# A change to a kernel

A Trainium2 kernel in raw Bass. Each change is traced through the code before it is run; then its result is given, and at the end why.

## The inputs

From the reference program:

~~~python
kernel_name = 'mk_metaformer_d1_conv_nhwc256_r4_3808c6'
~~~

The reference program's inputs, by name, type and shape:

~~~text
x: float32 [4, 32, 32, 64]
L0_conv_ln_g: float32 [64]
L0_conv_ln_b: float32 [64]
L0_conv_in_proj_w: float32 [256, 64]
L0_conv_conv_w: float32 [128, 4]
L0_conv_conv_b: float32 [128]
L0_conv_x_proj_w: float32 [36, 128]
L0_conv_dt_proj_w: float32 [128, 4]
L0_conv_dt_proj_b: float32 [128]
L0_conv_A_log: float32 [128, 16]
L0_conv_D: float32 [128]
L0_conv_out_proj_w: float32 [64, 128]
L0_conv_proj_w: float32 [64, 64]
L0_conv_proj_b: float32 [64]
L0_conv_skip_scale: float32 [1]
L0_ffn_gate_w: float32 [64, 8]
L0_ffn_gate_b: float32 [8]
L0_ffn_w1: float32 [8, 64, 256]
L0_ffn_b1: float32 [8, 256]
L0_ffn_w2: float32 [8, 256, 64]
L0_ffn_b2: float32 [8, 64]
~~~

## The kernel

This version passes the check below. Parts that the changes do not touch are left out, as marked.

~~~python
from contextlib import ExitStack
import concourse.bass as bass
from concourse import mybir
ALU = mybir.AluOpType
ACT = mybir.ActivationFunctionType
AX = mybir.AxisListType.X
F32 = mybir.dt.float32
BF16 = mybir.dt.bfloat16
I32 = mybir.dt.int32
P = 128
B, H, W, C = 4, 32, 32, 64
L = H * W
T = L // P
DI = 2 * C
N = 16
R = 4
TAPS = 4
HALF = 512
E, F = 8, 256
CAP = (B * L * 5 // 4 + E - 1) // E
ET = CAP // P
LN_C_EPS, LN_EPS = 1e-6, 1e-5
R_ONE, R_RES, R_PRB, R_ID, ROW = C, C + 1, 2 * C + 1, 2 * C + 2, 2 * C + 3
NOWHERE = 1 << 20
SENT = 16 * (T + 1)
class Chain:
    def __init__(self, eng, sem, turn, steps):
        self.eng, self.sem, self.base, self.steps, self.n = eng, sem, turn * steps, steps, 0
    def __call__(self, ins):
        self.n += 1
        assert self.n <= self.steps
        ins.then_inc(self.sem, 1)
        self.eng.wait_ge(self.sem, self.base + self.n)
    def end(self):
        assert self.n == self.steps, (self.n, self.steps)
def metaformer_layer(nc, x, ln_g, ln_b, in_proj_w, conv_w, conv_b, x_proj_w, dt_proj_w, dt_proj_b, A_log,
                     D, out_proj_w, proj_w, proj_b, skip_scale, gate_w, gate_b, w1, b1, w2, b2, out):
# ... lines 38 to 40 left out
    slots_dram = nc.dram_tensor("slots", (E * CAP, ROW), F32, kind="Internal").ap()
    with ExitStack() as ctx:
        def sb(name, shape, dt=F32):
            return ctx.enter_context(nc.sbuf_tensor(name, shape, dt))
        def sem(name):
            return ctx.enter_context(nc.semaphore(name))
        Bp = ctx.enter_context(nc.psum_tensor("Bp", [P, L], F32))
        Cp = ctx.enter_context(nc.psum_tensor("Cp", [P, L], F32))
        Yp = ctx.enter_context(nc.psum_tensor("Yp", [P, L], F32))
        M0 = ctx.enter_context(nc.psum_tensor("M0", [P, HALF], F32))
        M1 = ctx.enter_context(nc.psum_tensor("M1", [P, HALF], F32))
# ... lines 52 to 73 left out
        dtb = sb("dtb", [P, 1])
# ... lines 75 to 100 left out
        PW = sb("PW", [C + 1, C])
# ... lines 102 to 105 left out
        du = sb("du", [P, B, L])
# ... lines 107 to 115 left out
        tabs = sb("tabs", [P, L])
        trel = sb("trel", [P, L])
        te = sb("te", [P, L])
        dA = sb("dA", [P, 3, L])
        bx = sb("bx", [P, 2, L])
# ... lines 121 to 130 left out
        rows = sb("rows", [P, T, ROW])
# ... lines 132 to 136 left out
        before = sb("before", [P, E, T + 1], BF16)
# ... lines 138 to 140 left out
        def within(buf, start, *dims):
            size = 1
            for d in dims:
                size *= d
            flat = buf[:, :, :].rearrange("p a l -> p (a l)")[:, start:start + size]
            names = "abcd"[:len(dims)]
            if len(dims) == 1:
                return flat
            return flat.rearrange(f"p ({' '.join(names)}) -> p {' '.join(names)}",
                                  **{k: d for k, d in zip(names[1:], dims[1:])})
# ... lines 151 to 159 left out
        h1 = within(prod, 4 * CAP, 2, CAP)
        ye = within(dA, 0, 4, ET, C)
        yo = within(dA, 4 * ET * C, 2, ET, C)
        fin = within(dA, 2 * L, ET, C).bitcast(I32)
        x_first, x_rest = sem("x_first"), sem("x_rest")
        w_first, w_in, late_in = sem("w_first"), sem("w_in"), sem("late_in")
        pool_const, pool_init = sem("pool_const"), sem("pool_init")
        sel_done, taps_done = sem("sel_done"), sem("taps_done")
        conv_tr, conv_ev, w_fold, w_tr, w_ev, w_mm, w_ready, aneg_done, a_exp = map(
            sem, "conv_tr conv_ev w_fold w_tr w_ev w_mm w_ready aneg_done a_exp".split())
        n_sum, n_mean, n_xm, n_sq, n_var, n_rstd, n_z = map(sem, "n_sum n_mean n_xm n_sq n_var n_rstd n_z".split())
        (f_z, f_tr, f_top, f_mx, f_xcr, f_mz, f_zr, f_silu, f_gate, f_skx, f_bc, f_hi, f_rest, f_mid, f_lo, f_btr,
         f_parts, f_dt, f_am, f_ln, f_sq, f_less, f_high, f_pick, f_delta, f_du) = map(sem, (
             "f_z f_tr f_top f_mx f_xcr f_mz f_zr f_silu f_gate f_skx f_bc f_hi f_rest f_mid f_lo f_btr "
             "f_parts f_dt f_am f_ln f_sq f_less f_high f_pick f_delta f_du").split())
        s_B, s_mul, s_dA, s_scan, s_C, s_ccp, s_pD, s_pP, s_sum = map(sem, (
            "s_B s_mul s_dA s_scan s_C s_ccp s_pD s_pP s_sum").split())
        (b_yt, b_yg, b_op, b_y2, b_sum, b_xm, b_sq, b_var, b_n2, b_tr, b_n2T, b_pr, b_t1, b_sum3, b_sq3,
         b_var3, b_h3, b_tr3, b_h3T, b_gate, b_ld, b_ex, b_oh, b_pos, b_idx, b_pool, b_dve, b_dve2, b_dve3, b_sent) = map(sem, (
             "b_yt b_yg b_op b_y2 b_sum b_xm b_sq b_var b_n2 b_tr b_n2T b_pr b_t1 b_sum3 b_sq3 "
             "b_var3 b_h3 b_tr3 b_h3T b_gate b_ld b_ex b_oh b_pos b_idx b_pool b_dve b_dve2 b_dve3 b_sent").split())
        fill_done = sem("fill_done")
        e_in = [sem(f"e_in{e}") for e in range(E)]
        e_out = [sem(f"e_out{i}") for i in range(2)]
        e_zero, e_tr, e_xT, e_up, e_h0, e_h1, e_dn, e_y, e_yo, e_dve, e_diff = map(sem, (
            "e_zero e_tr e_xT e_up e_h0 e_h1 e_dn e_y e_yo e_dve e_diff").split())
        def at(buf, b):
            return buf[:, bass.ds(b, 1), :].rearrange("p b l -> p (b l)")
        def at_half(buf, b, q):
            return buf[:, bass.ds(b, 1), q * HALF:(q + 1) * HALF].rearrange("p b l -> p (b l)")
        def at_tiles(buf, b):
            return buf[:, bass.ds(b, 1), :, :].rearrange("p b t c -> p (b t) c")
        def over(col, n):
            return col.unsqueeze(2).broadcast_to([P, col.shape[1], n])
        def first(b):
            return isinstance(b, int) and b == 0
        def tiles(psum, n, k=T):
            return psum.rearrange("p (t c) -> p t c", t=k)[:, :, 0:n]
        HB = [slice(0, HALF), slice(HALF, L)]
        def bank(f, stage, q):
            if stage == "rows" or stage == "norm":
                return {"norm": (M0, M1), "rows": (M1,)}[stage][q][:, :]
            if not first(f):
                return (M1 if (stage, q) == ("conv", 0) else M0)[:, :]
            return {"conv": Yp, "gate": Cp, "step": Yp}[stage][:, HB[q]]
        def rows_psum(f):
            return bank(f, "rows", 0)[:, 0:T * 2 * N].rearrange("p (t r) -> p t r", t=T)
# ... lines 207 to 235 left out
        def _(pool):
# ... lines 237 to 256 left out
            po.iota(ids[:, :, :], pattern=[[L, B], [P, T]], base=0, channel_multiplier=1).then_inc(pool_init, 1)
            pool.wait_ge(pool_init, 4)
            pool.wait_ge(fill_done, 1)
            po.affine_select(out=ident[:, :], in_=ident[:, :], compare_op=ALU.not_equal, fill=1.0, base=0,
                             pattern=[[-1, P]], channel_multiplier=1)
# ... lines 262 to 267 left out
            for k in range(3):
                po.affine_select(out=sel1[:, :], in_=sel1[:, :], compare_op=ALU.not_equal, fill=1.0, base=-32 * k,
                                 pattern=[[-1, 2 * N]], channel_multiplier=1).then_inc(pool_const, 1)
                pool.wait_ge(pool_const, k + 1)
            po.tensor_copy(revc[:, :, :], revi[:, :, :]).then_inc(pool_const, 1)
            pool.wait_ge(pool_const, 4)
            pool.wait_ge(fill_done, 2)
            po.dma_start(slots_dram.rearrange("(k p) r -> p k r", p=P),
                         fill[:, :].unsqueeze(1).broadcast_to([P, E * ET, ROW])).then_inc(b_sent, 16)
            def rstd(link, s, var_sum, o):
                link(po.tensor_tensor(s[:, o, :], s[:, var_sum, :], invC[:, 0:T], ALU.mult))
                link(po.tensor_tensor(s[:, o + 1, :], s[:, o, :], eps5[:, :], ALU.add))
                link(po.tensor_tensor(s[:, o + 2, :], s[:, o + 1, :], mhalf[:, 0:T], ALU.pow))
            def input_norm(k, b0, b1):
                c, m = slice(b0 * T, b1 * T), (b1 - b0) * T
                z, xin = (buf[:, b0:b1].rearrange("p b t c -> p (b t) c") for buf in (fz, xs_in))
                pool.wait_ge(n_sum, k + 1)
                po.tensor_tensor(fs[:, 1, c], fs[:, 0, c], invC[:, 0:m], ALU.mult).then_inc(n_mean, 1)
                pool.wait_ge(n_mean, k + 1)
                po.tensor_tensor(z, xin, over(fs[:, 1, c], C), ALU.subtract).then_inc(n_xm, 1)
                pool.wait_ge(n_var, k + 1)
                link = Chain(pool, n_rstd, k, 3)
                link(po.tensor_tensor(fs[:, 3, c], fs[:, 2, c], in_scale[:, 0:m], ALU.mult))
                link(po.tensor_tensor(fs[:, 4, c], fs[:, 3, c], in_eps[:, 0:m], ALU.add))
                link(po.tensor_tensor(fs[:, 5, c], fs[:, 4, c], mhalf[:, 0:m], ALU.pow))
                link.end()
                if k == 1:
                    front(0, 13)
                po.tensor_tensor(z, z, over(fs[:, 5, c], C), ALU.mult).then_inc(n_z, 1)
            def scan(s, n):
                j = n // 2
                pool.wait_ge(s_ccp, 8 * s + j + 1)
                pool.wait_ge(s_scan, 16 * s + n + 1)
                if not (first(s) and j < 2):
                    pool.wait_ge(s_sum, 16 * s + n - 3)
                po.tensor_tensor(prod[:, 2 + j % 2, :], h[:, 1 + j % 2, :], csb[:, j % 2, :],
                                 ALU.mult).then_inc(s_pP, 1)
            def front(f, n):
                if n == 2:
                    if first(f):
                        pool.wait_ge(f_z, 1)
                        pool.wait_ge(w_fold, 1)
                    po.tensor_tensor(at_tiles(fz, f), at_tiles(fz, f), gskip[:, :].unsqueeze(1).broadcast_to([P, T, C]),
                                     ALU.mult)
                    pool.drain()
                    po.tensor_tensor(at_tiles(skx, f), at_tiles(fz, f), bskip[:, :].unsqueeze(1).broadcast_to([P, T, C]),
                                     ALU.add).then_inc(f_skx, 1)
                if n == 13:
                    pool.wait_ge(f_ln, f + 1)
                    po.tensor_tensor(tabs[:, :], yt_free[:, :], tabs[:, :], ALU.subtract).then_inc(f_less, 1)
                    po.tensor_tensor(trel[:, :], trel[:, :], at(du, f), ALU.add).then_inc(f_high, 1)
            def back(g, n):
                if n in (3, 8):
                    k = 0 if n == 3 else 1
                    pool.wait_ge((b_sum, b_sum3)[k], g + 1)
                    o = 10 * k
                    link = Chain(pool, b_pool, 2 * g + k, 4)
                    link(po.tensor_tensor(bs[:, o + 1, :], bs[:, o, :], invC[:, 0:T], ALU.mult))
                    src = (y2[:, :, :], rows[:, :, R_RES:R_RES + C])[k]
                    po.tensor_tensor(bxm[:, :, :], src, over(bs[:, o + 1, :], C), ALU.subtract).then_inc(b_xm, 1)
                    pool.wait_ge(b_xm, 2 * g + k + 1)
                    po.tensor_tensor((n2, rows)[k][:, :, 0:C], bxm[:, :, :], bxm[:, :, :],
                                     ALU.mult).then_inc((b_sq, b_sq3)[k], 1)
                    links[k] = link
                if n in (4, 9):
                    k = 0 if n == 4 else 1
                    o = 10 * k
                    pool.wait_ge((b_var, b_var3)[k], g + 1)
                    link = links[k]
                    rstd(link, bs, o + 2, o + 3)
                    link.end()
                    dst = (n2[:, :, 0:C], rows[:, :, 0:C])[k]
                    po.tensor_tensor(dst, bxm[:, :, :], over(bs[:, o + 5, :], C),
                                     ALU.mult).then_inc((b_n2, b_h3)[k], 1)
                if n == 16:
                    pool.wait_ge(b_idx, g + 1)
                    po.tensor_tensor(slot[:, :], chosen[:, :], zero[:, :], ALU.add)
                    pool.drain()
                    for t in range(T):
                        po.indirect_dma_start(slots_dram[:, :], bass.IndirectOffsetOnAxis(ap=slot[:, t:t + 1], axis=0),
                                              rows[:, t, :], None, bounds_check=last_slot,
                                              oob_is_err=False).then_inc(b_sent, 16)
                    po.dma_start(out_dram[bass.ds(g, 1)].rearrange("b p t c -> p (b t) c"),
                                 rows[:, :, R_RES:R_RES + C]).then_inc(b_sent, 16)
            links = [None, None]
            last_slot = po.to_reg(E * CAP - 1)
            input_norm(0, 0, 1)
            input_norm(1, 1, B)
            front(0, 2)
            def step(s, has_front, has_back):
                for n in range(16):
                    if has_back:
                        back(s - 1, n)
                    if has_front:
                        front(s + 1, n)
                    if n % 2:
                        scan(s, n)
                if has_back:
                    back(s - 1, 16)
            step(0, True, False)
            with pool.Fori(1, B - 1) as s:
                step(s, True, True)
            step(B - 1, False, True)
            for n in range(17):
                back(B - 1, n)
            pool.wait_ge(b_sent, 16 + SENT * B)
            for e in range(E):
                pool.wait_ge(e_yo, e + 1)
                for k in range(ET):
                    po.indirect_dma_start(out_rows, bass.IndirectOffsetOnAxis(
                        ap=xe[e][:, k, R_ID:R_ID + 1].bitcast(I32), axis=0), yo[:, e % 2, k, :], None,
                        bounds_check=B * L - 1, oob_is_err=False).then_inc(e_out[e % 2], 16)
            for i in range(2):
                pool.wait_ge(e_out[i], 16 * ET * len(range(i, E, 2)))
        @block.scalar
        def _(act):
            ac = nc.scalar
            def act_set():
                ac.preload_act_table_set("natural_log_exp_and_others")
            def front(f, n):
                if n == 0:
                    if first(f):
                        act.wait_ge(w_first, 16 * 5)
                    for q in range(2):
                        act.wait_ge(f_tr, 2 * f + q + 1)
                        ac.activation(xnT[0:C, 3 + q * HALF:3 + (q + 1) * HALF], bank(f, "norm", q)[0:C], ACT.Identity,
                                      bias=bcol[:, :], scale=gcol[:, :])
                        ac.activation(xnT[C:P, 2 + q * HALF:2 + (q + 1) * HALF], bank(f, "norm", q)[0:C],
                                      ACT.Identity, bias=bcol[:, :], scale=gcol[:, :]).then_inc(f_top, 1)
                if first(f):
                    if n in (3, 4):
                        q = n - 3
                        act.wait_ge(f_mx, q + 1)
                        ac.activation(u[:, 0, HB[q]], bank(f, "conv", q), ACT.Silu, bias=cb[:, :])
                        ins = ac.activation(yt_free[:, HB[q]], bank(f, "conv", q), ACT.Silu, bias=cb[:, :])
                        if q == 1:
                            ins.then_inc(f_silu, 1)
                    if n in (5, 6):
                        q = n - 5
                        act.wait_ge(f_mz, q + 1)
                        ins = ac.activation(sz[:, 0, HB[q]], bank(f, "gate", q), ACT.Silu)
                        if q == 1:
# ... lines 410 to 412 left out
                else:
                    if n in (3, 4):
                        q = n - 3
                        act.wait_ge(f_mx, 2 * f + q + 1)
                        ac.activation(at_half(u, f, q), bank(f, "conv", q), ACT.Identity, bias=cb[:, :]).then_inc(f_xcr, 1)
                    if n in (5, 6):
                        q = n - 5
                        act.wait_ge(f_mz, 2 * f + q + 1)
                        ac.activation(at_half(sz, f, q), M0[:, :], ACT.Copy).then_inc(f_zr, 1)
                    if n == 7:
                        act.drain()
                        ac.activation(yt_free[:, :], at(u, f), ACT.Silu)
                        ac.activation(at(u, f), at(u, f), ACT.Silu).then_inc(f_silu, 1)
                        ac.activation(at(sz, f), at(sz, f), ACT.Silu).then_inc(f_gate, 1)
                        act_set()
                if n == 9:
                    act.wait_ge(f_bc, f + 1)
                    ac.activation(bc[:, :, 0, :], rows_psum(f), ACT.Copy).then_inc(f_hi, 1)
                if n in (10, 11):
                    q = n - 10
                    act.wait_ge(f_dt, 2 * f + q + 1)
                    ac.activation(tabs[:, HB[q]], bank(f, "step", q), ACT.Abs, bias=dtb[:, :])
                    ac.activation(trel[:, HB[q]], bank(f, "step", q), ACT.Relu, bias=dtb[:, :]).then_inc(f_am, 1)
                if n == 11:
                    act.drain()
                    ac.activation(at(du, f), tabs[:, :], ACT.Exp, scale=-1.0)
                    act.drain()
                    ac.activation(yt_free[:, :], at(du, f), ACT.Copy, bias=1.0)
                if n == 12:
                    act.drain()
                    ac.activation(tabs[:, :], yt_free[:, :], ACT.Ln)
                    ac.activation(yt_free[:, :], yt_free[:, :], ACT.Copy, bias=-1.0).then_inc(f_ln, 1)
                    ac.activation(te[:, :], at(du, f), ACT.Square, scale=0.5 ** 0.5).then_inc(f_sq, 1)
                if n == 13:
                    act.wait_ge(f_btr, f + 1)
                    ac.activation(at(parts, f), M0b[0:96, :], ACT.Copy).then_inc(f_parts, 1)
            def decay(s, n):
                if n >= 3:
                    act.wait_ge(s_scan, 16 * s + n - 2)
                elif not first(s):
                    act.wait_ge(s_scan, 16 * s - (15 - n) % 3)
                ac.activation(dA[:, n % 3, :], delta[:, :], ACT.Exp, scale=aneg[:, n:n + 1]).then_inc(s_dA, 1)
            def scan(s, n):
                if n + 2 < 16:
                    decay(s, n + 2)
                if n % 2:
                    j = n // 2
                    act.wait_ge(s_C, 16 * s + n + 1)
                    if not (first(s) and j < 2):
                        act.wait_ge(s_pP, 8 * s + j - 1)
                    ac.activation(csb[:, j % 2, :], Cp[:, :], ACT.Copy).then_inc(s_ccp, 1)
            def back(g, n):
                if n in (5, 6, 10, 11):
                    k, q = n // 10, (n - 5) % 5
                    act.wait_ge((b_tr, b_tr3)[k], 2 * g + q + 1)
                    ac.activation(bT[:, HB[q]], M1[0:C + 1, :], ACT.Copy).then_inc((b_n2T, b_h3T)[k], 1)
                if n == 14:
                    act.wait_ge(b_ld, g + 1)
                    ac.activation(lex[:, :, :], ld[:, :, :], ACT.Exp).then_inc(b_ex, 1)
            ac.preload_act_table(ACT.Silu)
            def input_norm(k, b0, b1):
                act.wait_ge(n_xm, k + 1)
                ac.activation(squares[:, b0 * T:b1 * T, :], fz[:, b0:b1].rearrange("p b t c -> p (b t) c"),
                              ACT.Square).then_inc(n_sq, 1)
            input_norm(0, 0, 1)
            for n in range(8):
                front(0, n)
            act.wait_ge(w_in, 16 * 13)
            ac.activation(aneg[:, :], alog[:, :], ACT.Exp).then_inc(a_exp, 1)
            input_norm(1, 1, B)
            for n in range(8, 16):
                front(0, n)
            act.wait_ge(aneg_done, 1)
            def step(s, has_front, has_back):
                act.wait_ge(f_delta, s + 1)
                decay(s, 0)
                decay(s, 1)
                for n in range(16):
                    scan(s, n)
                    if has_back and n < 10:
                        back(s - 1, n)
                    if has_front:
                        front(s + 1, n)
                    if has_back and n >= 10:
                        back(s - 1, n)
# ... lines 498 to 503 left out
            def channels(e):
                act.wait_ge(e_tr, e + 1)
                if e >= 2:
                    act.wait_ge(e_up, 2 * (e - 1))
                ac.activation(xT[0:C, e % 2, :], Bp[0:C, 0:CAP], ACT.Copy).then_inc(e_xT, 1)
            channels(0)
            for e in range(E):
                act.wait_ge(e_up, 2 * e + 1)
                if e >= 2:
                    act.wait_ge(e_dn, e - 1)
                ac.activation(h0[:, e % 2, :], Cp[:, 0:CAP], ACT.Relu, bias=b1c[:, 2 * e:2 * e + 1]).then_inc(e_h0, 1)
                act.wait_ge(e_up, 2 * e + 2)
                ac.activation(h1[:, e % 2, :], Yp[:, 0:CAP], ACT.Relu,
                              bias=b1c[:, 2 * e + 1:2 * e + 2]).then_inc(e_h1, 1)
                if e + 1 < E:
                    channels(e + 1)
        @block.tensor
        def _(pe):
            te_ = nc.tensor
            idn = ident[:, :]
            def conv_weights():
                pe.wait_ge(w_first, 16 * 5)
                pe.wait_ge(pool_const, 4)
                te_.transpose(Cp[0:C, 256:384], wi[:, 1, :], idn)
                pe.wait_ge(taps_done, 1)
                te_.transpose(Cp[:, 0:128], taps[:, 0:2, :].rearrange("p k c -> p (k c)"), idn)
                te_.transpose(Cp[:, 128:256], taps[:, 2:4, :].rearrange("p k c -> p (k c)"), idn).then_inc(conv_tr, 1)
            def other_weights():
                te_.transpose(Bp[:, 384:416], xbc[:, :], ident[0:2 * N, 0:2 * N])
                te_.transpose(Bp[0:R, 512:640], dtw[:, :], idn)
                te_.transpose(Bp[:, 640:704], wo[:, :], ident[0:C, 0:C])
                te_.transpose(Bp[0:C, 704:768], pw[:, :], ident[0:C, 0:C])
                te_.transpose(Bp[:, 768:784], b1r[:, :], ident[0:2 * E, 0:2 * E]).then_inc(w_tr, 1)
            def weight_products():
                pe.wait_ge(w_ev, 1)
                te_.matmul(Bp[:, 0:P], xdt[:, :], dtwT[:, :], start=True, stop=True)
                te_.matmul(Bp[0:C + 1, 784:784 + C], gfold[:, :], pwT[:, :], start=True, stop=False)
                te_.matmul(Bp[0:C + 1, 784:784 + C], last1[:, :], pb[:, :], start=False, stop=True).then_inc(w_mm, 1)
                pe.wait_ge(w_ready, 1)
            def front(f, n):
                if n == 0:
                    pe.wait_ge(f_z, f + 1)
                    if not first(f):
                        pe.wait_ge(f_parts, f)
                    for q in range(2):
                        for t in range(4):
                            ins = te_.transpose(bank(f, "norm", q)[0:C + 1, t * P:(t + 1) * P], zt[:, 4 * q + t, :],
                                                idn)
                        ins.then_inc(f_tr, 1)
                if n in (2, 3):
                    q = n - 2
                    pe.wait_ge(f_top, 2 * f + q + 1)
                    if q == 1 and not (isinstance(f, int) and f <= 1):
                        pe.wait_ge(b_y2, f - 1)
                    if first(f):
                        pe.wait_ge(conv_ev, 1)
                    dst = bank(f, "conv", q)
                    te_.matmul(dst, tapA[:, :], xnT[:, q * HALF:(q + 1) * HALF], start=True, stop=False)
                    te_.matmul(dst, tapB[:, :], xnT[:, 2 + q * HALF:2 + (q + 1) * HALF], start=False,
                               stop=True).then_inc(f_mx, 1)
                if n in (4, 5):
                    q = n - 4
                    if not first(f):
                        pe.wait_ge((f_xcr, f_zr)[q], 2 * f - q)
                    te_.matmul(bank(f, "gate", q), wzT[:, :], xnT[0:C, 3 + q * HALF:3 + (q + 1) * HALF], start=True,
                               stop=True).then_inc(f_mz, 1)
                if n in (9, 10):
                    q = n - 9
                    if not first(f):
                        if q == 0:
                            pe.wait_ge(f_zr, 2 * f)
                        else:
                            pe.wait_ge(f_am, 2 * f + 1)
                    te_.matmul(bank(f, "step", q), wdt[:, :], at_half(u, f, q), start=True, stop=True).then_inc(f_dt, 1)
                if n == 8:
                    pe.wait_ge(f_silu, f + 1)
                    if not (isinstance(f, int) and f <= 1):
                        pe.wait_ge(b_t1, f - 1)
                    for t in range(T):
                        ins = te_.matmul(bank(f, "rows", 0)[:, t * 2 * N:(t + 1) * 2 * N], yt_free[:, t * P:(t + 1) * P], bcT[:, :],
                                         start=True, stop=True)
                    ins.then_inc(f_bc, 1)
                if n == 12:
                    pe.wait_ge(f_lo, f + 1)
                    pe.wait_ge(f_am, 2 * f + 2)
                    for t in range(T):
                        ins = te_.transpose(M0b[0:96, t * P:(t + 1) * P],
                                            bc[:, t, :, :].rearrange("p k r -> p (k r)"), identb[:, :])
                    ins.then_inc(f_btr, 1)
            def spread(dst, row, s, done):
                for q in range(2):
                    ins = te_.matmul(dst[:, HB[q]], sel[:, row, :], at_half(parts, s, q), start=True, stop=True)
                ins.then_inc(done, 1)
            def add_state(s, n):
                j = n // 2
                pe.wait_ge((s_pD, s_pP)[n % 2], 8 * s + j + 1)
                if n == 0 and not first(s):
                    pe.wait_ge(b_yt, s)
                for q in range(2):
                    ins = te_.matmul(Yp[:, HB[q]], idn, prod[:, 2 * (n % 2) + j % 2, HB[q]], start=(n == 0),
                                     stop=(n == 15), skip_group_check=True)
                ins.then_inc(s_sum, 1)
            def spread_B(s, n):
                pe.wait_ge(s_mul, 16 * s + n)
                spread(Bp, n, s, s_B)
            def spreads(s, n):
                if n + 2 < 16:
                    spread_B(s, n + 2)
                if n + 1 < 16:
                    pe.wait_ge((s_pD, s_ccp)[n % 2], 8 * s + n // 2 + 1)
                    spread(Cp, N + n + 1, s, s_C)
            def back(g, n):
                if n == 1:
                    pe.wait_ge(b_yg, g + 1)
                    for t in range(T):
                        ins = te_.matmul(M0[:, t * C:(t + 1) * C], yt[:, t * P:(t + 1) * P], woT[:, :], start=True,
                                         stop=True)
                    ins.then_inc(b_op, 1)
                if n in (4, 5, 10, 11):
                    k, q = n // 10, (n - 4) % 6
                    if q == 0:
                        pe.wait_ge((b_n2, b_h3)[k], g + 1)
                        pe.wait_ge((b_y2, b_t1)[k], g + 1)
                    else:
                        pe.wait_ge((b_n2T, b_h3T)[k], 2 * g + 1)
                    src = (n2, rows)[k]
                    for t in range(4):
                        ins = te_.transpose(M1[0:C + 1, t * P:(t + 1) * P], src[:, 4 * q + t, 0:C + 1], idn)
                    ins.then_inc((b_tr, b_tr3)[k], 1)
                if n == 6:
                    pe.wait_ge(b_n2T, 2 * g + 2)
                    for t in range(T):
                        ins = te_.matmul(M1[:, t * C:(t + 1) * C], bT[:, t * P:(t + 1) * P], PW[:, :], start=True,
                                         stop=True)
                    ins.then_inc(b_pr, 1)
                if n == 12:
                    pe.wait_ge(late_in, 16 * 5)
                    pe.wait_ge(b_h3T, 2 * g + 2)
                    for t in range(T):
                        ins = te_.matmul(M1[:, t * E:(t + 1) * E], bT[:, t * P:(t + 1) * P], gw[:, :], start=True,
                                         stop=True)
                    ins.then_inc(b_gate, 1)
                if n == 14:
                    pe.wait_ge(b_oh, g + 1)
                    te_.matmul(M1[:, T * E:2 * T * E], tri[:, :], oh[:, :, 1:T + 1], start=True, stop=False,
                               skip_group_check=True)
                    te_.matmul(M1[:, T * E:2 * T * E], ones[:, :], before[:, :, 0:T], start=False, stop=True,
                               skip_group_check=True).then_inc(b_pos, 1)
            conv_weights()
            for n in range(7):
                front(0, n)
            pe.wait_ge(w_fold, 1)
            other_weights()
            weight_products()
            for n in range(8, 13):
                front(0, n)
            pe.wait_ge(sel_done, 1)
            sums = [[], [0], []] + [[n - 2] for n in range(3, 12)] + [[], [10], [11], [12]]
            def step(s, has_front, has_back):
                pe.wait_ge(f_parts, s + 1)
                if has_back:
                    pe.wait_ge(s_mul, 16 * s)
                spread(Bp, 0, s, s_B)
                if has_back:
                    pe.wait_ge(s_ccp, 8 * s)
                spread(Cp, N, s, s_C)
                if has_back:
                    add_state(s - 1, 13)
                    add_state(s - 1, 14)
                spread_B(s, 1)
                if has_back:
                    add_state(s - 1, 15)
                for n in range(16):
                    for m in sums[n]:
                        add_state(s, m)
                    if has_front:
                        front(s + 1, n)
                    if has_front and n == 1:
                        pe.wait_ge(f_top, 2 * s + 3)
                    if has_front and n == 4:
                        pe.wait_ge(f_xcr, 2 * s + 1)
                    if has_front and n == 10:
                        pe.wait_ge(f_rest, s + 2)
                    if has_back:
                        back(s - 1, n)
                    spreads(s, n)
                if has_back:
                    back(s - 1, 16)
# ... lines 692 to 699 left out
            def turn(e):
                pe.wait_ge(e_in[e], 16)
                if e:
                    pe.wait_ge(e_xT, e)
                for k in range(ET):
                    ins = te_.transpose(Bp[0:C, k * P:(k + 1) * P], xe[e][:, k, 0:C], idn)
                ins.then_inc(e_tr, 1)
            def up(e):
                pe.wait_ge(e_xT, e + 1)
                for k, dst in enumerate((Cp, Yp)):
                    if e:
                        pe.wait_ge((e_h0, e_h1)[k], e)
                    for c in (slice(0, HALF), slice(HALF, CAP)):
                        ins = te_.matmul(dst[:, c], w1s[:, e, k * P:(k + 1) * P], xT[:, e % 2, c], start=True,
                                         stop=True)
                    ins.then_inc(e_up, 1)
            def down(e):
                pe.wait_ge(e_h0, e + 1)
                pe.wait_ge(e_h1, e + 1)
                if e >= 2:
                    pe.wait_ge(e_y, e - 1)
                for k in range(ET):
                    for i, hid in enumerate((h0, h1)):
                        ins = te_.matmul((M0, M1)[e % 2][:, k * C:(k + 1) * C], hid[:, e % 2, k * P:(k + 1) * P],
                                         w2s[:, e, i, :], start=(i == 0), stop=(i == 1))
                ins.then_inc(e_dn, 1)
# ... lines 726 to 738 left out
        def _(dve):
            ve = nc.vector
            X = mybir.AxisListType.X
            def input_sum(k, c):
                dve.wait_ge((x_first, x_rest)[k], 16)
                ve.reduce_sum(fs[:, 0, c], xs_in[:, :, :, :].rearrange("p b t c -> p (b t) c")[:, c, :],
                              X).then_inc(n_sum, 1)
            def input_squares(k, c):
                dve.wait_ge(n_sq, k + 1)
                ve.reduce_sum(fs[:, 2, c], squares[:, c, :], X).then_inc(n_var, 1)
            def normed_tiles(f):
                dve.wait_ge(n_z, 1 if first(f) else 2)
                ve.tensor_copy(zt[:, :, 0:C], at_tiles(fz, f)).then_inc(f_z, 1)
            def front(f, n):
                if n == 9:
                    dve.wait_ge(f_hi, f + 1)
                    ve.tensor_tensor(rest[:, :, :], rows_psum(f), bc[:, :, 0, :], ALU.subtract).then_inc(f_rest, 1)
                    dve.wait_ge(f_rest, f + 1)
                    ve.tensor_copy(bc[:, :, 1, :], rest[:, :, :]).then_inc(f_mid, 1)
                    dve.wait_ge(f_mid, f + 1)
                    ve.tensor_tensor(bc[:, :, 2, :], rest[:, :, :], bc[:, :, 1, :], ALU.subtract).then_inc(f_lo, 1)
                if n == 14:
                    dve.wait_ge(f_less, f + 1)
                    dve.wait_ge(f_sq, f + 1)
                    ve.tensor_scalar(small[:, :], at(du, f), 2.0 ** -10, None, ALU.is_lt)
                    dve.drain()
                    ve.copy_predicated(tabs[:, :], small[:, :], te[:, :]).then_inc(f_pick, 1)
                if n == 15:
                    dve.wait_ge(f_pick, f + 1)
                    dve.wait_ge(f_high, f + 1)
                    if not first(f):
                        dve.wait_ge(s_dA, 16 * f)
                    ve.tensor_tensor(delta[:, :], trel[:, :], tabs[:, :], ALU.subtract).then_inc(f_delta, 1)
                    dve.wait_ge(f_delta, f + 1)
                    ve.tensor_tensor(at(du, f), delta[:, :], at(u, f), ALU.mult).then_inc(f_du, 1)
            def drive(s, n):
                dve.wait_ge(s_B, 16 * s + n + 1)
                ve.tensor_tensor(bx[:, n % 2, :], Bp[:, :], at(du, s), ALU.mult).then_inc(s_mul, 1)
            def scan(s, n):
                j, own = n // 2, n % 2 == 0
                hb = h[:, 0 if own else 1 + j % 2, :]
                if not own and not (first(s) and j < 2):
                    dve.wait_ge(s_pP, 8 * s + j - 1)
                dve.wait_ge(s_mul, 16 * s + n + 1)
                dve.wait_ge(s_dA, 16 * s + n + 1)
                ve.tensor_tensor_scan(hb, dA[:, n % 3, :], bx[:, n % 2, :], 0.0, ALU.mult, ALU.add).then_inc(s_scan, 1)
                if n + 1 < 16:
                    drive(s, n + 1)
                if own:
                    dve.wait_ge(s_scan, 16 * s + n + 1)
                    dve.wait_ge(s_C, 16 * s + n + 1)
                    if not (first(s) and j < 2):
                        dve.wait_ge(s_sum, 16 * s + n - 3)
                    ve.tensor_tensor(prod[:, j % 2, :], Cp[:, :], hb, ALU.mult).then_inc(s_pD, 1)
            def back(g, n):
                if n == 0:
                    dve.wait_ge(s_sum, 16 * g + 16)
                    ve.scalar_tensor_tensor(yt[:, :], at(u, g), Dcol[:, :], Yp[:, :], ALU.mult,
                                            ALU.add).then_inc(b_yt, 1)
                    dve.wait_ge(b_yt, g + 1)
                    dve.wait_ge(f_gate, g + 1)
                    ve.tensor_tensor(yt[:, :], yt[:, :], at(sz, g), ALU.mult).then_inc(b_yg, 1)
                if n == 2:
                    dve.wait_ge(b_op, g + 1)
                    dve.wait_ge(f_skx, g + 1)
                    ve.tensor_tensor(y2[:, :, :], tiles(M0[:, :], C), at_tiles(skx, g), ALU.add).then_inc(b_y2, 1)
                    dve.wait_ge(b_y2, g + 1)
                    ve.reduce_sum(bs[:, 0, :], y2[:, :, :], X).then_inc(b_sum, 1)
                if n in (3, 8):
                    k = n // 8
                    dve.wait_ge((b_sq, b_sq3)[k], g + 1)
                    ve.reduce_sum(bs[:, 10 * k + 2, :], (n2, rows)[k][:, :, 0:C], X).then_inc((b_var, b_var3)[k], 1)
                if n == 7:
                    dve.wait_ge(b_pr, g + 1)
                    dve.wait_ge(b_sent, 16 + SENT * g)
                    t1 = rows[:, :, R_RES:R_RES + C]
                    ve.tensor_tensor(t1, tiles(M1[:, :], C), at_tiles(xs_in, g), ALU.add).then_inc(b_t1, 1)
                    dve.wait_ge(b_t1, g + 1)
                    ve.reduce_sum(bs[:, 10, :], t1, X).then_inc(b_sum3, 1)
                if n == 13:
                    link = Chain(dve, b_dve, g, 3)
                    lg = tiles(M1[:, 0:T * E], E)
                    dve.wait_ge(b_gate, g + 1)
                    link(ve.tensor_reduce(bs[:, 20, :], lg, X, ALU.max))
                    ve.tensor_tensor(ld[:, :, :], lg, over(bs[:, 20, :], E), ALU.subtract).then_inc(b_ld, 1)
                    dve.wait_ge(b_ld, g + 1)
                    link(ve.scalar_tensor_tensor(lrev[:, :, :], ld[:, :, :], 0.0, revc[:, :, :], ALU.is_equal,
                                                 ALU.mult))
# ... lines 827 to 831 left out
                    ve.tensor_tensor_scan(before[:, :, :].rearrange("p e t -> p (e t)"),
                                          resets[:, :, :].rearrange("p e t -> p (e t)"),
                                          oh[:, :, :].rearrange("p e t -> p (e t)"), 0.0, ALU.mult,
                                          ALU.add).then_inc(b_oh, 1)
                    dve.wait_ge(b_oh, g + 1)
                    link(ve.tensor_copy(oh[:, :, 0:1], before[:, :, T:T + 1]))
                    link.end()
                if n == 15:
                    dve.wait_ge(b_ex, g + 1)
                    link = Chain(dve, b_dve3, g, 7)
                    link(ve.reduce_sum(bs[:, 22, :], lex[:, :, :], X))
# ... lines 843 to 845 left out
                    link(ve.tensor_scalar(bs[:, 23, :], bs[:, 21, :], -float(CAP), float(E * CAP), ALU.mult, ALU.add))
                    dve.wait_ge(b_pos, g + 1)
                    link(ve.tensor_tensor(lpo[:, :, :], M1[:, T * E:2 * T * E].rearrange("p (e t) -> p t e", e=E),
                                          oh[:, :, 1:T + 1].rearrange("p e t -> p t e"), ALU.mult))
# ... lines 850 to 853 left out
                    link.end()
                    ve.tensor_tensor(chosen[:, :], bs[:, 26, :], bs[:, 25, :], ALU.add).then_inc(b_idx, 1)
            one, rest_of_x = slice(0, T), slice(T, B * T)
            ve.memset(w1s[C:P, :, :], 0.0)
# ... lines 858 to 873 left out
            ve.tensor_scalar(gskip[:, :], gskip[:, :], skcol[:, :], None, ALU.mult)
            ve.tensor_scalar(bskip[:, :], bskip[:, :], skcol[:, :], None, ALU.mult).then_inc(w_fold, 1)
            input_sum(1, rest_of_x)
            dve.wait_ge(w_tr, 1)
            for dst, src in ((bcT[:, :], Bp[:, 384:416]), (dtwT[:, :], Bp[0:R, 512:640]), (woT[:, :], Bp[:, 640:704]),
                             (pwT[:, :], Bp[0:C, 704:768]), (b1c[:, :], Bp[:, 768:784])):
                ins = ve.tensor_copy(dst, src)
            ins.then_inc(w_ev, 1)
            dve.wait_ge(w_mm, 1)
            ve.tensor_copy(wdt[:, :], Bp[:, 0:P])
            ve.tensor_copy(PW[:, :], Bp[0:C + 1, 784:784 + C]).then_inc(w_ready, 1)
            ve.tensor_copy(sel[:, :, :], sel1[:, :].unsqueeze(2).broadcast_to([96, 2 * N, P])).then_inc(sel_done, 1)
            dve.wait_ge(a_exp, 1)
            ve.tensor_scalar(aneg[:, :], aneg[:, :], -1.0, None, ALU.mult).then_inc(aneg_done, 1)
            input_squares(1, rest_of_x)
            for n in range(4, 16):
                front(0, n)
            def step(s, has_front, has_back):
                dve.wait_ge(f_du, s + 1)
                drive(s, 0)
                if has_front:
                    normed_tiles(s + 1)
                for n in range(16):
                    scan(s, n)
                    if has_back:
                        back(s - 1, n)
                    if has_front:
                        front(s + 1, n)
                if has_back:
                    back(s - 1, 16)
# ... lines 904 to 911 left out
            for e in range(E):
# ... lines 913 to 915 left out
                ve.tensor_tensor(y, tiles((M0, M1)[e % 2][:, 0:ET * C], C, ET),
                                 b2s[:, e, :].unsqueeze(1).broadcast_to([P, ET, C]), ALU.add).then_inc(e_y, 1)
                dve.wait_ge(e_y, e + 1)
                link(ve.tensor_tensor(y, y, xe[e][:, :, R_PRB:R_PRB + 1].broadcast_to([P, ET, C]), ALU.mult))
                ve.tensor_tensor(diff, y, y, ALU.subtract).then_inc(e_diff, 1)
                ve.tensor_scalar(cl, y, 1e4, -1e4, ALU.min, ALU.max)
                link(ve.tensor_tensor(ok, y, y, ALU.is_equal))
# ... lines 923 to 926 left out
                if e >= 2:
                    dve.wait_ge(e_out[e % 2], 16 * ET * (e // 2))
                ve.tensor_tensor(yo[:, e % 2], cl, xe[e][:, :, R_RES:R_RES + C], ALU.add).then_inc(e_yo, 1)
                link(ve.tensor_copy(ok[:, 0:1, 0:1], cl[:, 0:1, 0:1]))
                link.end()
_INS = ['x', 'L0_conv_ln_g', 'L0_conv_ln_b', 'L0_conv_in_proj_w', 'L0_conv_conv_w', 'L0_conv_conv_b',
# ... lines 933 to 935 left out
_OUTS = [((4, 32, 32, 64), 'float32')]
def kernel(**inputs):
# ... lines 938 to 943 left out
    for name in _INS:
        a = _np.ascontiguousarray(inputs[name])
        arrays[f"in_{name}_dram"] = a
        args.append(nc.dram_tensor(f"in_{name}_dram", a.shape, _mybir.dt.from_np(a.dtype), kind="ExternalInput").ap())
    for i, (shape, dtype) in enumerate(_OUTS):
        dt = _mybir.dt.from_np(_np.dtype(dtype))
        args.append(nc.dram_tensor(f"out_{i}_dram", shape, dt, kind="ExternalOutput").ap())
# ... lines 951 to 955 left out
~~~

## The check

Each version is built for the chip and then run in the instruction-level simulator with its race detector on. The run must end, and the outputs must be finite and agree with the reference within bounds. A version can fail by a data race, a semaphore race, a deadlock, NaN or inf, wrong values, a read of memory that it has not written, or a refusal by the build. The simulator fills memory that was never written with NaN and refuses most reads of bytes that still belong to an earlier tile.

## Change 1, to the kernel above

~~~diff
--- before.py
+++ after.py
@@ -22,7 +22,7 @@
 LN_C_EPS, LN_EPS = 1e-6, 1e-5
 R_ONE, R_RES, R_PRB, R_ID, ROW = C, C + 1, 2 * C + 1, 2 * C + 2, 2 * C + 3
 NOWHERE = 1 << 20
-SENT = 16 * (T + 1)
+SENT = 16 * T
 class Chain:
     def __init__(self, eng, sem, turn, steps):
         self.eng, self.sem, self.base, self.steps, self.n = eng, sem, turn * steps, steps, 0
@@ -169,15 +169,15 @@
             sem, "conv_tr conv_ev w_fold w_tr w_ev w_mm w_ready aneg_done a_exp".split())
         n_sum, n_mean, n_xm, n_sq, n_var, n_rstd, n_z = map(sem, "n_sum n_mean n_xm n_sq n_var n_rstd n_z".split())
         (f_z, f_tr, f_top, f_mx, f_xcr, f_mz, f_zr, f_silu, f_gate, f_skx, f_bc, f_hi, f_rest, f_mid, f_lo, f_btr,
-         f_parts, f_dt, f_am, f_ln, f_sq, f_less, f_high, f_pick, f_delta, f_du) = map(sem, (
+         f_parts, f_dt, f_am, f_abs, f_exp, f_one, f_ln, f_sq, f_less, f_high, f_pick, f_delta, f_du) = map(sem, (
              "f_z f_tr f_top f_mx f_xcr f_mz f_zr f_silu f_gate f_skx f_bc f_hi f_rest f_mid f_lo f_btr "
-             "f_parts f_dt f_am f_ln f_sq f_less f_high f_pick f_delta f_du").split())
+             "f_parts f_dt f_am f_abs f_exp f_one f_ln f_sq f_less f_high f_pick f_delta f_du").split())
         s_B, s_mul, s_dA, s_scan, s_C, s_ccp, s_pD, s_pP, s_sum = map(sem, (
             "s_B s_mul s_dA s_scan s_C s_ccp s_pD s_pP s_sum").split())
         (b_yt, b_yg, b_op, b_y2, b_sum, b_xm, b_sq, b_var, b_n2, b_tr, b_n2T, b_pr, b_t1, b_sum3, b_sq3,
-         b_var3, b_h3, b_tr3, b_h3T, b_gate, b_ld, b_ex, b_oh, b_pos, b_idx, b_pool, b_dve, b_dve2, b_dve3, b_sent) = map(sem, (
+         b_var3, b_h3, b_tr3, b_h3T, b_gate, b_ld, b_ex, b_oh, b_pos, b_idx, b_pool, b_dve, b_dve2, b_dve3, b_res, b_sent) = map(sem, (
              "b_yt b_yg b_op b_y2 b_sum b_xm b_sq b_var b_n2 b_tr b_n2T b_pr b_t1 b_sum3 b_sq3 "
-             "b_var3 b_h3 b_tr3 b_h3T b_gate b_ld b_ex b_oh b_pos b_idx b_pool b_dve b_dve2 b_dve3 b_sent").split())
+             "b_var3 b_h3 b_tr3 b_h3T b_gate b_ld b_ex b_oh b_pos b_idx b_pool b_dve b_dve2 b_dve3 b_res b_sent").split())
         fill_done = sem("fill_done")
         e_in = [sem(f"e_in{e}") for e in range(E)]
         e_out = [sem(f"e_out{i}") for i in range(2)]
@@ -291,8 +291,6 @@
                 link(po.tensor_tensor(fs[:, 4, c], fs[:, 3, c], in_eps[:, 0:m], ALU.add))
                 link(po.tensor_tensor(fs[:, 5, c], fs[:, 4, c], mhalf[:, 0:m], ALU.pow))
                 link.end()
-                if k == 1:
-                    front(0, 13)
                 po.tensor_tensor(z, z, over(fs[:, 5, c], C), ALU.mult).then_inc(n_z, 1)
             def scan(s, n):
                 j = n // 2
@@ -348,7 +346,7 @@
                                               rows[:, t, :], None, bounds_check=last_slot,
                                               oob_is_err=False).then_inc(b_sent, 16)
                     po.dma_start(out_dram[bass.ds(g, 1)].rearrange("b p t c -> p (b t) c"),
-                                 rows[:, :, R_RES:R_RES + C]).then_inc(b_sent, 16)
+                                 rows[:, :, R_RES:R_RES + C]).then_inc(b_res, 16)
             links = [None, None]
             last_slot = po.to_reg(E * CAP - 1)
             input_norm(0, 0, 1)
@@ -370,7 +368,7 @@
             step(B - 1, False, True)
             for n in range(17):
                 back(B - 1, n)
-            pool.wait_ge(b_sent, 16 + SENT * B)
+            pool.wait_ge(b_res, 16 * B)
             for e in range(E):
                 pool.wait_ge(e_yo, e + 1)
                 for k in range(ET):
@@ -425,20 +423,31 @@
                         ac.activation(at(u, f), at(u, f), ACT.Silu).then_inc(f_silu, 1)
                         ac.activation(at(sz, f), at(sz, f), ACT.Silu).then_inc(f_gate, 1)
                         act_set()
-                if n == 9:
+                if n == 9 and not first(f) or n == 11.5:
                     act.wait_ge(f_bc, f + 1)
                     ac.activation(bc[:, :, 0, :], rows_psum(f), ACT.Copy).then_inc(f_hi, 1)
-                if n in (10, 11):
+                if first(f) and n in (10, 11):
+                    act.wait_ge(f_dt, n - 9)
+                    ac.activation(tabs[:, HB[n - 10]], bank(f, "step", n - 10), ACT.Abs,
+                                  bias=dtb[:, :]).then_inc(f_abs, 1)
+                if first(f) and n == 11:
+                    act.drain()
+                    ac.activation(at(du, f), tabs[:, :], ACT.Exp, scale=-1.0).then_inc(f_exp, 1)
+                if first(f) and n == 12:
+                    act.wait_ge(f_one, 1)
+                    ac.activation(tabs[:, :], bx[:, 0, :], ACT.Ln).then_inc(f_ln, 1)
+                    ac.activation(te[:, :], at(du, f), ACT.Square, scale=0.5 ** 0.5).then_inc(f_sq, 1)
+                if not first(f) and n in (10, 11):
                     q = n - 10
                     act.wait_ge(f_dt, 2 * f + q + 1)
                     ac.activation(tabs[:, HB[q]], bank(f, "step", q), ACT.Abs, bias=dtb[:, :])
                     ac.activation(trel[:, HB[q]], bank(f, "step", q), ACT.Relu, bias=dtb[:, :]).then_inc(f_am, 1)
-                if n == 11:
+                if not first(f) and n == 11:
                     act.drain()
                     ac.activation(at(du, f), tabs[:, :], ACT.Exp, scale=-1.0)
                     act.drain()
                     ac.activation(yt_free[:, :], at(du, f), ACT.Copy, bias=1.0)
-                if n == 12:
+                if not first(f) and n == 12:
                     act.drain()
                     ac.activation(tabs[:, :], yt_free[:, :], ACT.Ln)
                     ac.activation(yt_free[:, :], yt_free[:, :], ACT.Copy, bias=-1.0).then_inc(f_ln, 1)
@@ -480,7 +489,7 @@
             act.wait_ge(w_in, 16 * 13)
             ac.activation(aneg[:, :], alog[:, :], ACT.Exp).then_inc(a_exp, 1)
             input_norm(1, 1, B)
-            for n in range(8, 16):
+            for n in (10, 11, 11.5, 12, 13):
                 front(0, n)
             act.wait_ge(aneg_done, 1)
             def step(s, has_front, has_back):
@@ -569,11 +578,13 @@
                                stop=True).then_inc(f_mz, 1)
                 if n in (9, 10):
                     q = n - 9
-                    if not first(f):
+                    if first(f):
+                        pe.wait_ge(f_silu, f + 1)
+                    else:
                         if q == 0:
                             pe.wait_ge(f_zr, 2 * f)
                         else:
-                            pe.wait_ge(f_am, 2 * f + 1)
+                            pe.wait_ge(f_am, 2 * f - 1)
                     te_.matmul(bank(f, "step", q), wdt[:, :], at_half(u, f, q), start=True, stop=True).then_inc(f_dt, 1)
                 if n == 8:
                     pe.wait_ge(f_silu, f + 1)
@@ -585,7 +596,8 @@
                     ins.then_inc(f_bc, 1)
                 if n == 12:
                     pe.wait_ge(f_lo, f + 1)
-                    pe.wait_ge(f_am, 2 * f + 2)
+                    if not first(f):
+                        pe.wait_ge(f_am, 2 * f)
                     for t in range(T):
                         ins = te_.transpose(M0b[0:96, t * P:(t + 1) * P],
                                             bc[:, t, :, :].rearrange("p k r -> p (k r)"), identb[:, :])
@@ -655,7 +667,7 @@
             pe.wait_ge(w_fold, 1)
             other_weights()
             weight_products()
-            for n in range(8, 13):
+            for n in (9, 10, 8, 12):
                 front(0, n)
             pe.wait_ge(sel_done, 1)
             sums = [[], [0], []] + [[n - 2] for n in range(3, 12)] + [[], [10], [11], [12]]
@@ -758,6 +770,9 @@
                     dve.wait_ge(f_mid, f + 1)
                     ve.tensor_tensor(bc[:, :, 2, :], rest[:, :, :], bc[:, :, 1, :], ALU.subtract).then_inc(f_lo, 1)
                 if n == 14:
+                    if first(f):
+                        dve.wait_ge(f_ln, 1)
+                        ve.tensor_tensor(tabs[:, :], bx[:, 1, :], tabs[:, :], ALU.subtract).then_inc(f_less, 1)
                     dve.wait_ge(f_less, f + 1)
                     dve.wait_ge(f_sq, f + 1)
                     ve.tensor_scalar(small[:, :], at(du, f), 2.0 ** -10, None, ALU.is_lt)
@@ -811,6 +826,8 @@
                 if n == 7:
                     dve.wait_ge(b_pr, g + 1)
                     dve.wait_ge(b_sent, 16 + SENT * g)
+                    if not first(g):
+                        dve.wait_ge(b_res, 16 * g)
                     t1 = rows[:, :, R_RES:R_RES + C]
                     ve.tensor_tensor(t1, tiles(M1[:, :], C), at_tiles(xs_in, g), ALU.add).then_inc(b_t1, 1)
                     dve.wait_ge(b_t1, g + 1)
@@ -885,8 +902,17 @@
             ve.tensor_copy(sel[:, :, :], sel1[:, :].unsqueeze(2).broadcast_to([96, 2 * N, P])).then_inc(sel_done, 1)
             dve.wait_ge(a_exp, 1)
             ve.tensor_scalar(aneg[:, :], aneg[:, :], -1.0, None, ALU.mult).then_inc(aneg_done, 1)
+            for q in range(2):
+                dve.wait_ge(f_abs, q + 1)
+                ve.tensor_scalar(trel[:, HB[q]], bank(0, "step", q), dtb[:, :], 0.0, ALU.add, ALU.max)
             input_squares(1, rest_of_x)
-            for n in range(4, 16):
+            dve.wait_ge(f_exp, 1)
+            ve.tensor_scalar(bx[:, 0, :], at(du, 0), 1.0, None, ALU.add).then_inc(f_one, 1)
+            dve.wait_ge(f_one, 1)
+            ve.tensor_scalar(bx[:, 1, :], bx[:, 0, :], -1.0, None, ALU.add)
+            ve.tensor_tensor(trel[:, :], trel[:, :], at(du, 0), ALU.add).then_inc(f_high, 1)
+            dve.wait_ge(f_high, 1)
+            for n in (9, 14, 15):
                 front(0, n)
             def step(s, has_front, has_back):
                 dve.wait_ge(f_du, s + 1)
~~~

### Trace

1. The hunks in order.
- `SENT` becomes 16*T = 128.
- New semaphores are `f_abs`, `f_exp`, `f_one` and `b_res`.
- Pool loses `front(0, 13)` inside `input_norm(1)`.
- The residual store to `out_dram` counts on `b_res`, and Pool's tail waits `b_res` instead of `b_sent`.
- ACT gets its own first-batch branch: `tabs`, `du[0]`, `te`, Yp and `bx[:, 0]`, with the `bc` copy moved to n = 11.5.
- PE changes its `f_am` thresholds, waits `f_silu` at 9, and runs 9, 10, 8, 12.
- DVE takes over `trel`, the +1 and -1 in `bx`, `f_less` and `f_high` for batch 0.
- DVE `back` at 7 waits `b_res`.

2. Names. Both lists put `f_abs f_exp f_one` after `f_am` and `b_res` before `b_sent`, in the tuple and in the string alike, so each name gets its own semaphore. About 120 are in use, and the Trainium skill gives 256 per core.

3. Counts on `b_sent`. The fill gives 16, and each batch gives T = 8 scatters of 16, so 128. DVE at n == 7 waits `16 + SENT * g`: 16, 144, 272, 400. Batch g's scatters are issued only after `b_idx` g+1, which DVE increments after this wait. The value at the wait therefore cannot exceed the threshold, and only full completion of every earlier DMA reaches it.

4. Counts on `b_res`. There is one store of 16 per batch. DVE waits `16 * g` before it overwrites `rows[:, :, R_RES:R_RES + C]`. In the loop with s = 1, g = 0 is an expression, so `first(g)` is false and the wait is for 0, which is met at once. For g = 3 it is 48, with exactly three stores issued. The tail waits 64 for all four.

5. Is the dropped tail wait on `b_sent` needed? Pool's scatters into `out_rows` must follow the residual stores; `b_res` 64 orders that. The reads of `slots_dram` into `xe` must follow the slot scatters. Those loads stand in left-out lines, so their wait is not visible. The old Pool wait sat on Pool's own queue in front of `e_yo`, which already needs `e_in`; it could not have guarded those loads.

6. `f_am` trips. Batch 0 no longer increments it. Batch 1 gives 1 at n = 10 and 2 at n = 11. PE's q = 1 wait is 2f - 1 = 1, and n = 12 waits 2f = 2. For f = 3 four increments precede; the waits are 5 and 6. Every threshold names the intended Relu.

7. PE's first-batch order. At n = 9 it waits `f_silu` 1, attached to ACT's last activation on conv half 1, so both halves of `u` are written and both Yp banks read. `wdt` follows from `w_ready`. Then 8 writes M1 from `yt_free` and `bcT`, which `w_ev` covers. Step 12 writes M0b without an `f_am` wait. For batch 0 the step bank is Yp, and M0 was last read under `f_top`, which PE waited at n = 2.

8. Can ACT and DVE meet in a Yp bank? ACT's Abs on half q increments `f_abs`, and DVE reads `bank(0, "step", q)` only after `f_abs` q+1. While DVE reads bank half 0, ACT may read half 1, which is a different 2 KiB bank. PE next writes Yp in `add_state(0, 0)` after `s_pD` 1, incremented by DVE much later in its strict FIFO. No pair meets in one bank.

9. The operands of that DVE read: one PSUM tensor, a [P, 1] fp32 pointer `dtb`, an immediate 0.0, output to SBUF. The Trainium skill permits one PSUM input on VectorE. `dtb` is used by ACT after `w_first` and `w_in`, and `f_abs` carries that order to DVE. max(x + b, 0) is the Relu it replaces.

10. Same-engine hazards on DVE. The skill says that the DRAIN does not make a read-after-write safe. `trel` is written in two halves, then read after the `f_one` wait, whose producer is later in the FIFO. `bx[:, 0]` is read for the -1 after `f_one`. `bx[:, 1]` is written before the `f_high` instruction, and `f_high` 1 is waited before `front(0, 9)`, so its read at n == 14 is covered. `tabs` is changed in place and `f_less` is waited before `copy_predicated`. Each read has a completion wait in front of it.

11. ACT's side. `tabs` is drained before Exp. DVE waits `f_exp` before reading `du[0]`. ACT waits `f_one` before Ln of `bx[:, 0]`; that also shows Exp has finished, so Ln may overwrite `tabs` and Square may read `du`. DVE waits `f_ln` and `f_sq` before it touches `tabs`, `te` and `du`. `drive(0, 0)` rewrites `bx[:, 0]` after `f_du`, behind the `f_ln` wait. The arithmetic is the same: ((1+x) - 1) - ln(1+x), subtracted from relu + x.

12. Does a cycle appear? DVE waits `f_abs` before `input_squares(1)`. ACT reaches n = 10 after `input_norm(1)`, which needs `n_xm` 2, which needs `n_sum` 2, issued by DVE earlier. `f_dt` needs `f_silu` and `w_ready`, both earlier. ACT 11.5 needs `f_bc` from PE 8, which stands before PE 12. ACT 12 needs `f_one`; DVE gets there through `n_sq` 2 and `f_exp`, both earlier on ACT. DVE's `front(0, 9)` needs `f_hi` from 11.5. PE 12 then needs `f_lo`, and ACT 13 needs `f_btr`. Pool's `n_var` 2 follows `input_squares(1)` and nobody in this chain waits on `n_z` 2. The chain is acyclic.

13. Mixed incrementers. `f_less` and `f_high` get their first count from DVE and later ones from Pool. Could Pool's count for batch 1 meet DVE's wait for 1? Pool waits `f_ln` 2, which ACT gives in `step(0)` after `f_delta` 1, and DVE increments that after both waits. The increments are ordered. With Pool's `front(0, 13)` removed, nothing counts twice.

14. Reuse in batch 1. ACT rewrites `tabs`, `trel` and `te` after `f_delta` 1. It rewrites `yt_free` at n == 7; PE's reading was closed by `f_bc`, waited at 11.5. ACT's n == 9 runs only for later batches, and 11.5 never occurs in `range(16)`, so `f_hi` counts once per batch.

15. Early aliases of `bx` are possible, since `squares` and other definitions are in left-out lines. `squares` has B*T*C = 2048 floats, exactly the size of `bx`. If it lay there, `n_sq` 2 still precedes the first `bx` write on DVE, but `input_squares(1)` precedes it in program order only. Other aliases cannot be checked.

16. Weighing. No printed line shows a missing order, a wrong count or an illegal operand. The riskiest new access is DVE's early use of `bx` as scratch shared with ACT's Ln; `dve.wait_ge(f_ln, 1)` closes it before `drive` overwrites it. The residual risk is in unseen aliases and in the unseen wait for the slot loads. The forecast is a pass.

Verdict before the run: it passes the check (chance of passing: 85 in 100).

### Result

The version passed the check.

## Why change 1 passed

A near version failed with a data race:

~~~text
PsumBankConflict: PSUM bank conflict (core 0): Activation READ(Yp) and the earlier DVE READ(Yp) both use PSUM bank 4, partitions 0-31, and nothing orders them: the earlier instruction is DVE instruction #27 and engine Activation is only synchronized with DVE instructions through #24.
Prior Instruction I-2198 : DVE TensorScalarPtr wait:S[f_dt]>=1 out=[dt.float32@trel_set:[[1024, 128], [1, 512]]] in=[dt.float32@Yp_set:[[1024, 128], [1, 512]], dt.float32@dtb_set:[[1, 128], [1, 1]], 0] op0=AluOpType.add reverse0=False op1=AluOpType.max reverse1=False apply_transpose=False is_tensor_scalar_addr=False is_scalar_tensor_tensor=False is_tensor_tensor_scan=False negate_second_output=False 
[cut]
~~~

From that version to this one:

~~~diff
--- before.py
+++ after.py
@@ -170,7 +170,7 @@
         n_sum, n_mean, n_xm, n_sq, n_var, n_rstd, n_z = map(sem, "n_sum n_mean n_xm n_sq n_var n_rstd n_z".split())
         (f_z, f_tr, f_top, f_mx, f_xcr, f_mz, f_zr, f_silu, f_gate, f_skx, f_bc, f_hi, f_rest, f_mid, f_lo, f_btr,
-         f_parts, f_dt, f_am, f_exp, f_one, f_ln, f_sq, f_less, f_high, f_pick, f_delta, f_du) = map(sem, (
+         f_parts, f_dt, f_am, f_abs, f_exp, f_one, f_ln, f_sq, f_less, f_high, f_pick, f_delta, f_du) = map(sem, (
              "f_z f_tr f_top f_mx f_xcr f_mz f_zr f_silu f_gate f_skx f_bc f_hi f_rest f_mid f_lo f_btr "
-             "f_parts f_dt f_am f_exp f_one f_ln f_sq f_less f_high f_pick f_delta f_du").split())
+             "f_parts f_dt f_am f_abs f_exp f_one f_ln f_sq f_less f_high f_pick f_delta f_du").split())
         s_B, s_mul, s_dA, s_scan, s_C, s_ccp, s_pD, s_pP, s_sum = map(sem, (
             "s_B s_mul s_dA s_scan s_C s_ccp s_pD s_pP s_sum").split())
@@ -429,5 +429,6 @@
                 if first(f) and n in (10, 11):
                     act.wait_ge(f_dt, n - 9)
-                    ac.activation(tabs[:, HB[n - 10]], bank(f, "step", n - 10), ACT.Abs, bias=dtb[:, :])
+                    ac.activation(tabs[:, HB[n - 10]], bank(f, "step", n - 10), ACT.Abs,
+                                  bias=dtb[:, :]).then_inc(f_abs, 1)
                 if first(f) and n == 11:
                     act.drain()
@@ -903,5 +904,5 @@
             ve.tensor_scalar(aneg[:, :], aneg[:, :], -1.0, None, ALU.mult).then_inc(aneg_done, 1)
             for q in range(2):
-                dve.wait_ge(f_dt, q + 1)
+                dve.wait_ge(f_abs, q + 1)
                 ve.tensor_scalar(trel[:, HB[q]], bank(0, "step", q), dtb[:, :], 0.0, ALU.add, ALU.max)
             input_squares(1, rest_of_x)
~~~

The easiest place to break is Yp in batch 0. ACT's Abs reads `bank(f, "step", n - 10)`, and DVE now reads the same bank to make `trel`. PSUM's skill page says that two engines on one bank and quadrant collide even when both only read. The order comes from `.then_inc(f_abs, 1)` on each Abs and `dve.wait_ge(f_abs, q + 1)` before each DVE read. DVE therefore enters a half after ACT has left it, while ACT may be in the other half, a different bank.

The near version differs only there. Its DVE waited `f_dt, q + 1`, the same matmul signal that ACT waits on, so both readers could start together. Its message names that pair: an Activation read of Yp and a DVE TensorScalarPtr with `wait:S[f_dt]>=1`, both in bank 4, with nothing ordering them. Bp and Cp take two banks each, so bank 4 fits Yp's first half.

The other new handoffs also close: `f_exp`, `f_one` and `f_ln` order `du`, `bx` and `tabs`, and `b_res` counts 16 per batch. The run supports this on the simulator; a chip run is not run.

The trace in hindsight. The forecast was right. Step 8 decided it: it tied DVE's Yp read to `f_abs` q+1 and put ACT's concurrent read in the other bank, which is the order that the near version lacked. One sentence of step 11 is false: DVE does not wait `f_ln` and `f_sq` before it touches `du` and `tabs`. It reads `du[0]` after `f_exp` alone, for `bx[:, 0]` and for `f_high`, and it changes `tabs` after `f_ln` but before it waits `f_sq`. Neither is a race, because ACT's Square only reads `du` and writes `te`. Recounted: `b_sent` thresholds 16, 144, 272, 400; `b_res` 48 for g = 3 and 64 at the tail; `f_am` 1 and 2 for batch 1, 5 and 6 for batch 3. Step 16 ranked `bx` above Yp as the riskiest access, although the near version broke at Yp. Step 5 (loads of `slots_dram`) and step 15 (aliases of `bx`) rested on left-out lines; the pass settles both for the simulator only.

To carry over. When a second engine takes over a read of a PSUM bank that another engine still reads, check that its wait is on the first reader's completion; a shared wait on the matmul leaves the two reads unordered.
